# A change to a kernel

A Trainium2 kernel in raw Bass. Each change is traced through the code before it is run; then its result is given, and at the end why.

## The inputs

From the reference program:

~~~python
kernel_name = 'mk_vit_tower_d2_tok_img768_r4_dc9360'
~~~

The reference program's inputs, by name, type and shape:

~~~text
x: float32 [64, 3, 96, 96]
L0_tok_ln1_g: float32 [768]
L0_tok_ln1_b: float32 [768]
L0_tok_W: float32 [768, 192]
L0_tok_b: float32 [192]
L0_tok_ln2_g: float32 [192]
L0_tok_ln2_b: float32 [192]
L0_tok_cls_token: float32 [192]
L0_tok_pos_embed: float32 [1, 37, 192]
L0_attn_Wq: float32 [192, 256]
L0_attn_Wk: float32 [192, 256]
L0_attn_Wv: float32 [192, 256]
L0_attn_Wo: float32 [256, 192]
L0_attn_Wg: float32 [192, 192]
L0_ffn_phi: float32 [192, 64, 1]
L0_ffn_scale: float32 [1]
L0_ffn_w1: float32 [64, 192, 768]
L0_ffn_b1: float32 [64, 768]
L0_ffn_w2: float32 [64, 768, 192]
L0_ffn_b2: float32 [64, 192]
L1_attn_fc1_w: float32 [96, 192]
L1_attn_fc1_b: float32 [96]
L1_attn_convA_w: float32 [64, 96]
L1_attn_convA_b: float32 [64]
L1_attn_convB_w: float32 [96, 64]
L1_attn_convB_b: float32 [96]
L1_attn_qkv_w: float32 [288, 96]
L1_attn_qkv_b: float32 [288]
L1_attn_rpb: float32 [4, 9, 9]
L1_attn_proj_w: float32 [96, 96]
L1_attn_proj_b: float32 [96]
L1_attn_fc2_w: float32 [192, 96]
L1_attn_fc2_b: float32 [192]
L1_ffn_gate_w: float32 [8, 192]
L1_ffn_w13: float32 [8, 1024, 192]
L1_ffn_w2: float32 [8, 192, 512]
L1_ffn_norm_w: float32 [8, 192]
~~~

## The kernel

This version passes the check below. Parts that the changes do not touch are left out, as marked.

~~~python
from contextlib import ExitStack
import concourse.bass as bass
from concourse import mybir
from concourse.alu_op_type import AluOpType as ALU
import numpy as np
ACT = mybir.ActivationFunctionType
AX = mybir.AxisListType
F32 = mybir.dt.float32
I32 = mybir.dt.int32
B, C_IN, IMG, PATCH = 64, 3, 96, 16
NP_ = (IMG // PATCH) ** 2
S = NP_ + 1
# ... lines 13 to 16 left out
TP = GB * S
T = 22
# ... lines 19 to 27 left out
WN, CONV, NHN = 96, 64, 4
DN = WN // NHN
# ... lines 30 to 34 left out
VT = T + 4
VW = 32
PAIR = 2 * TP
EX, EH = 8, 512
# ... lines 39 to 49 left out
PACK_C = [("fc1", HALF, 2 * WN), ("conva", WN, CONV), ("convb", CONV, WN), ("wq", WN, WN), ("wk", WN, WN),
          ("wv", WN, WN), ("proj", NHN * VW, WN), ("fc2", WN, ED), ("bv", TP, WN), ("bfc2", TP, ED),
          ("bfc1", WN, 1), ("bconva", CONV, 1), ("bconvb", WN, 1), ("bq", WN, 1), ("bk", WN, 1), ("bproj", WN, 1),
          ("head", WN, NHN), ("router", HALF, 2 * EX), ("before", TP, TP), ("count", TP, SP_), ("number", TP, T), ("spare", SP_, NST), ("real", TP, T),
# ... lines 54 to 60 left out
def after(t, k):
    return not isinstance(t, int) or t >= k
def over_tiles(eng, stages, n, unroll=2, tail=0):
    lags = max(lag for lag, _ in stages)
    head = -(-(lags + 2) // unroll) * unroll
    stop = head + (n - tail - head) // unroll * unroll
    def turn(s):
        for lag, step in stages:
            if 0 <= s - lag < n:
                step(s - lag, (s - lag) % unroll)
    for s in range(head):
        turn(s)
    with eng.Fori(head, stop - unroll + 1, unroll) as i:
        for u in range(unroll):
            for lag, step in stages:
                step(i + (u - lag), (u - lag) % unroll)
    for s in range(stop, n + lags):
        turn(s)
def tower(nc, ins, rows_out, dbg=None, stop=99):
    with ExitStack() as ctx:
# ... lines 81 to 89 left out
        bank = [ctx.enter_context(nc.psum_tensor(f"bank{i}", [128, 512], F32)) for i in range(8)]
# ... lines 91 to 113 left out
        Cc = {name: of(cc, colC, name) for name in colC}
# ... lines 115 to 195 left out
        near = [sb(f"near{v}", [TP, NHN, KW]) for v in range(2)]
        bias = [sb(f"bias{v}", [TP, NHN, KW]) for v in range(4)]
        xg = sb("xg", [WN, XCOLS])
        kT = sb("kT", [WN, XCOLS])
        hp = [sb(f"hp{b}", [TP, 2, ED]) for b in range(2)]
        hpT = [sb(f"hpT{b}", [HALF, 2, PAIR]) for b in range(2)]
        fx = [sb(f"fx{b}", [WN, PAIR]) for b in range(2)]
        fa = [sb(f"fa{b}", [CONV, PAIR]) for b in range(2)]
        fs = [sb(f"fs{b}", [WN, PAIR]) for b in range(2)]
        vsrc = [sb(f"vsrc{b}", [WN, TP]) for b in range(2)]
        vn = [sb(f"vn{q}", [TP, NHN, VW]) for q in range(4)]
        vl = [sb(f"vl{i}", [TP, NHN, VW]) for i in range(3)]
        qx = [sb(f"qx{b}", [WN, NHN, TP]) for b in range(2)]
        nl = [sb(f"nl{q}", [TP, NHN, KW]) for q in range(4)]
        nm = [sb(f"nm{b}", [TP, NHN]) for b in range(2)]
        nn = [sb(f"nn{b}", [TP, NHN]) for b in range(2)]
        nsum = [sb(f"nsum{b}", [TP, NHN]) for b in range(2)]
        nr = [sb(f"nr{b}", [TP, NHN]) for b in range(2)]
        pTa = [sb(f"pTa{b}", [TP, NHN, 2, TP]) for b in range(2)]
        pTb = [sb(f"pTb{b}", [S, NHN, TP]) for b in range(2)]
        noT = [sb(f"noT{b}", [NHN * VW, TP]) for b in range(2)]
        nz = [sb(f"nz{b}", [WN, TP]) for b in range(2)]
# ... lines 218 to 276 left out
        s_fv = sem("value_source_copied")
        s_fV = sem("value_product")
        s_fVc = sem("values_stored")
        s_nQ = sem("query_product")
        s_nq = sem("queries_spread")
        s_nS = sem("near_scores")
# ... lines 283 to 288 left out
        s_nA = sem("near_av")
        s_nr = sem("near_reciprocal")
        s_nw = sem("near_weights_normalized")
        s_noc = sem("near_oT_copied")
# ... lines 293 to 396 left out
        def embed_sp(sp):
# ... lines 398 to 405 left out
            over_tiles(sp, [(0, load_x)], T, unroll=4)
            sp.dma_start(cb[:], ins["cb"]).then_inc(s_cbi, 16)
            sp.dma_start(cc[:], ins["cc"]).then_inc(s_cci, 16)
        def embed_pool(pool):
# ... lines 410 to 417 left out
            over_tiles(pool, [(0, gain)], T)
# ... lines 419 to 421 left out
        def h_norm_constants(dve, layer):
# ... lines 423 to 434 left out
            nc.vector.reciprocal(hrs[:], hsd[:]).then_inc(s_ln, 1)
        def attention_act(act):
# ... lines 437 to 449 left out
            def values(t, b):
# ... lines 451 to 455 left out
            over_tiles(act, [(0, copy_hT), (1, features), (1, values)], T)
        def embed_act(act):
# ... lines 458 to 468 left out
            over_tiles(act, [(0, std_x), (2, std_y)], T)
        def embed_dve(dve):
# ... lines 471 to 491 left out
            def shift(t, q):
                b = q % 2
                dve.wait_ge(s_xsd, t + 1)
                nc.vector.reciprocal(xrs[b][:], xsd[b][:]).then_inc(s_xrs, 1)
# ... lines 496 to 511 left out
            def norm_y(t, q):
                b = q % 2
                dve.wait_ge(s_ysd, t + 1)
                nc.vector.reciprocal(yrs[b][:], ysd[b][:]).then_inc(s_yrs, 1)
# ... lines 516 to 522 left out
            over_tiles(dve, [(0, stats_x), (1, shift), (2, bias_y), (3, norm_y), (4, stats_h)], T, unroll=4)
        def attention_dve(dve):
# ... lines 525 to 545 left out
            def normalize_out(t, b):
# ... lines 547 to 549 left out
                nc.vector.reciprocal(rden[b][:], den[b][:]).then_inc(s_bd, 1)
# ... lines 551 to 554 left out
            def residual(t, b):
# ... lines 556 to 561 left out
            over_tiles(dve, [(0, normalize), (3, mask), (2, feature), (4, residual), (3, normalize_out)], T)
        def embed_pe(pe):
# ... lines 564 to 580 left out
            over_tiles(pe, [(0, product)], T, unroll=4)
        def attention_pe(pe):
# ... lines 583 to 611 left out
            def values(t, b):
# ... lines 613 to 630 left out
            over_tiles(pe, [(0, transpose_h), (2, scores), (1, products), (3, project), (2, values)], T)
        def dispatch_act(act):
# ... lines 633 to 643 left out
            def exps(t, q):
# ... lines 645 to 658 left out
            over_tiles(act, [(0, copy_T), (1, exps), (3, store)], T, unroll=4)
        def dispatch_dve(dve):
# ... lines 661 to 663 left out
            nc.vector.reciprocal(phinv[:], phinv[:]).then_inc(s_ph, 1)
# ... lines 665 to 677 left out
            nc.vector.reciprocal(hnorm[:], hnorm[:]).then_inc(s_ph, 1)
# ... lines 679 to 698 left out
            def weights(t, q):
                b = q % 2
                dve.wait_ge(s_cce, t + 1)
                nc.vector.reciprocal(crec[b][:], csum[b][:]).then_inc(s_ccr, 1)
# ... lines 703 to 707 left out
                nc.vector.reciprocal(drec[b][:], dsum[b][:]).then_inc(s_cds, 1)
# ... lines 709 to 712 left out
            def spread(t, q):
# ... lines 714 to 718 left out
            over_tiles(dve, [(0, normalize), (3, spread), (1, maxima), (1, weights)], T, unroll=4)
        def dispatch_pe(pe):
# ... lines 721 to 734 left out
            def logits(t, q):
# ... lines 736 to 759 left out
            over_tiles(pe, [(1, logits), (0, transpose_x), (3, inputs), (2, transpose_d)], T, unroll=4)
        def experts_sp(sp):
            def load(p, q):
                if isinstance(p, int) and p == RING // 2:
# ... lines 764 to 774 left out
            over_tiles(sp, [(0, load), (RING, store)], NPAIR, unroll=RING)
        def experts_pool(pool):
# ... lines 777 to 782 left out
            over_tiles(pool, [(0, stage)], NPAIR, unroll=RING)
        def experts_act(act):
# ... lines 785 to 800 left out
            over_tiles(act, [(0, copy_h), (1, gelu), (2, output)], NPAIR, unroll=RING)
        def hidden_bank(b, part):
            return bank[2 * b + part][:, 0:HB // 2 * 128].rearrange("p (j k) -> p j k", j=HB // 2)
        def experts_dve(dve):
# ... lines 805 to 821 left out
            over_tiles(dve, [(0, copy_h), (1, bias)], NPAIR, unroll=RING)
        def experts_pe(pe):
# ... lines 824 to 841 left out
                if after(p, 1):
                    pe.wait_ge(s_db, p)
                for j in range(HB):
                    k = j % (HB // 2) * 128
                    last = nc.tensor.transpose(bank[4 + j // (HB // 2)][:, k:k + 128], eh[b][:, j, :], ident)
                last.then_inc(s_dt, 1)
            def output(p, q):
                b = q % 2
                pe.wait_ge(s_w2[q], 16 // RING * (p - q) + 16)
                pe.wait_ge(s_dg, p + 1)
                if after(p, 2):
                    pe.wait_ge(s_do, p - 1)
                for j in range(HB):
                    for e in range(2):
                        last = nc.tensor.matmul(bank[6 + b][e * B:(e + 1) * B, 0:ED], eg[b][:, j, e, :], w2s[q][:, e, j, :], start=(j == 0), stop=(j == HB - 1))
                last.then_inc(s_dy, 1)
            over_tiles(pe, [(0, hidden), (1, transposes), (2, output)], NPAIR, unroll=RING)
        def combine_sp(sp):
            for b in range(2):
                sp.wait_ge(s_eo[b], 16 * NPAIR // 2)
            def load(t, q):
                if after(t, 4):
                    sp.wait_ge(s_ey, t - 3)
                m = t * GB
                sp.dma_start(e1[q][0:NE], ys_of[:, bass.ds(m, 1), :]).then_inc(s_w1[q], 16)
                if not (isinstance(t, int) and t == T - 1):
                    sp.dma_start(e1[q][NE:2 * NE], ys_of[:, bass.ds(m + 1, 1), :]).then_inc(s_w1[q], 16)
                    sp.dma_start(e2[q][:], ys_of[:, bass.ds(m + 2, 1), :]).then_inc(s_w1[q], 16)
            over_tiles(sp, [(0, load)], T, unroll=4, tail=1)
        def combine_pool(pool):
            def bias(t, q):
                pool.wait_ge(s_w1[q], 12 * (t - q) + n_w1 + (48 if not (isinstance(t, int) and t == T - 1) else 16))
                nc.gpsimd.tensor_tensor(e1[q][:], e1[q][:], Bc["b2r"], ALU.add)
                nc.gpsimd.tensor_tensor(e2[q][:], e2[q][:], Bc["b2r"][0:NE], ALU.add).then_inc(s_eb, 1)
            over_tiles(pool, [(0, bias)], T, unroll=4, tail=1)
        def combine_act(act):
            def copy(t, b):
                act.wait_ge(s_eT, t + 1)
                if after(t, 2):
                    act.wait_ge(s_ey, t - 1)
                nc.scalar.copy(c1[b][:], bank[6][:, 0:TP]).then_inc(s_eTa, 1)
            over_tiles(act, [(0, copy)], T)
        def combine_dve(dve):
            def spread(t, b):
                if after(t, 2):
                    dve.wait_ge(s_eT, t - 1)
                nc.vector.tensor_tensor(cw[b][:], ce[:, t, :].unsqueeze(1).to_broadcast([TP, GB, NE]), image.unsqueeze(2).to_broadcast([TP, GB, NE]), ALU.mult).then_inc(s_ecw, 1)
            def copy(t, b):
                dve.wait_ge(s_eT, t + 1)
                if after(t, 2):
                    dve.wait_ge(s_ey, t - 1)
                nc.vector.tensor_copy(c2[b][:], bank[7][0:NE, 0:TP]).then_inc(s_eTd, 1)
            def residual(t, b):
                dve.wait_ge(s_ey, t + 1)
                nc.vector.tensor_tensor(h[:, t, :], h[:, t, :], bank[b][0:TP, 0:ED], ALU.add).then_inc(s_h, 1)
                dve.wait_ge(s_h, 2 * T + t + 1)
                nc.vector.bn_stats(hst[:, t, :], h[:, t, :]).then_inc(s_hst, 1)
            over_tiles(dve, [(0, spread), (1, copy), (2, residual)], T)
        def combine_pe(pe):
            pe.wait_ge(s_do, NPAIR)
            def transposes(t, q):
                b = q % 2
                pe.wait_ge(s_ecw, t + 1)
                if after(t, 1):
                    pe.wait_ge(s_eTa, t)
                    pe.wait_ge(s_eTd, t)
                spread = cw[b][:].rearrange("p g n -> p (g n)")
                nc.tensor.transpose(bank[6][:, 0:TP], spread[:, 0:128], ident[0:TP, 0:TP])
                nc.tensor.transpose(bank[7][0:NE, 0:TP], spread[:, 128:3 * NE], ident[0:TP, 0:TP]).then_inc(s_eT, 1)
            def product(t, q):
                b = q % 2
                pe.wait_ge(s_eTa, t + 1)
                pe.wait_ge(s_eTd, t + 1)
                pe.wait_ge(s_eb, t + 1)
                if after(t, 2):
                    pe.wait_ge(s_h, 2 * T + t - 1)
                nc.tensor.matmul(bank[b][0:TP, 0:ED], c1[b][:], e1[q][:], start=True, stop=False)
                nc.tensor.matmul(bank[b][0:TP, 0:ED], c2[b][:], e2[q][:], start=False, stop=True).then_inc(s_ey, 1)
            over_tiles(pe, [(0, transposes), (1, product)], T, unroll=4)
        def value_columns(j):
# ... lines 922 to 928 stand in the diff
            sp.dma_start(masks[:], ins["masks"]).then_inc(s_nin, 16)
            for v in range(2):
                sp.dma_start(near[v][:], ins["near"][v]).then_inc(s_nin, 16)
            for b in range(2):
                sp.dma_start(w13[b][:], ins["w13"][b]).then_inc(s_w13[b], 16)
                sp.dma_start(w2r[b][:], ins["w2r"][b]).then_inc(s_w2r[b], 16)
        def near_pool(pool):
            pool.wait_ge(s_ey, T)
            nc.gpsimd.memset(xg[:, 0:PADR * S], 0.0)
            nc.gpsimd.memset(xg[:, XCOLS - PADR * S:XCOLS], 0.0)
            nc.gpsimd.memset(kT[:, 0:PADR * S], 0.0)
            nc.gpsimd.memset(kT[:, XCOLS - PADR * S:XCOLS], 0.0)
            for v in vn + vl:
                last = nc.gpsimd.memset(v[:], 0.0)
            last.then_inc(s_pad, 1)
            def add_normalized(p, b):
                pool.wait_ge(s_hn, 2 * T + 2 * p + 2)
                nc.gpsimd.tensor_tensor(h[:, bass.ds(2 * p, 2), :], h[:, bass.ds(2 * p, 2), :], hp[b][:], ALU.add).then_inc(s_ha, 1)
            over_tiles(pool, [(0, add_normalized)], T // 2)
            pool.wait_ge(s_ha, T // 2)
            pool.wait_ge(s_fg, T // 2)
            def source(j):
                if after(j, 2):
                    pool.wait_ge(s_fV, j - 1)
                nc.gpsimd.tensor_copy(vsrc[j % 2 if isinstance(j, int) else source.b][:], xg[:, bass.ds(value_columns(j), TP)]).then_inc(s_fv, 1)
            def sources(t, q):
                source.b = q % 2
                for j in value_tiles(t):
                    source(j)
            def normalize_w(t, q):
                b = q % 2
                pool.wait_ge(s_nr, t + 1)
                nc.gpsimd.tensor_tensor(nl[q][:], nl[q][:], nr[b][:].unsqueeze(2).to_broadcast([TP, NHN, KW]), ALU.mult).then_inc(s_nw, 1)
            def residual(t, q):
                b = q % 2
# ... lines 964 to 969 stand in the diff
            def copy_T(p, b):
                act.wait_ge(s_hTr, 2 * T + p + 1)
                if after(p, 2):
                    act.wait_ge(s_f1, p - 1)
                nc.scalar.copy(hpT[b][:], bank[0][0:HALF, 0:2 * PAIR].rearrange("p (c q) -> p c q", c=2)).then_inc(s_hTc, 1)
            def conva(p, b):
                act.wait_ge(s_fA, p + 1)
                if after(p, 2):
                    act.wait_ge(s_fB, p - 1)
                nc.scalar.activation(fa[b][:], bank[2][0:CONV, 0:PAIR], ACT.Identity, bias=Cc["bconva"]).then_inc(s_fAc, 1)
            def gelu(p, b):
                act.wait_ge(s_fs, p + 1)
                nc.scalar.activation(xg[:, bass.ds(PADR * S + p * PAIR, PAIR)], fs[b][:], ACT.Gelu).then_inc(s_fg, 1)
            over_tiles(act, [(0, copy_T), (2, conva), (3, gelu)], T // 2)
        def near_dve(dve):
            h_norm_constants(dve, 2)
            dve.wait_ge(s_ln, 15)
            dve.wait_ge(s_cci, 16)
            dve.wait_ge(s_pad, 1)
            def normalize(p, b):
                if after(p, 2):
                    dve.wait_ge(s_hTr, 2 * T + p - 1)
                    dve.wait_ge(s_ha, p - 1)
                for i in range(2):
                    last = nc.vector.tensor_scalar(hp[b][:, i, :], h[:, 2 * p + i, :], hmean[:, bass.ds(2 * p + i, 1)], hrs[:, bass.ds(2 * p + i, 1)], ALU.subtract, ALU.mult)
                last.then_inc(s_hn, 2)
            def fc1(p, b):
                dve.wait_ge(s_f1, p + 1)
                if after(p, 2):
                    dve.wait_ge(s_fs, p - 1)
                    dve.wait_ge(s_fA, p - 1)
                nc.vector.tensor_scalar(fx[b][:], bank[1][0:WN, 0:PAIR], Cc["bfc1"], None, ALU.add).then_inc(s_f1c, 1)
            def convb(p, b):
                dve.wait_ge(s_fB, p + 1)
                if after(p, 2):
                    dve.wait_ge(s_fg, p - 1)
                nc.vector.scalar_tensor_tensor(out=fs[b][:], in0=bank[3][0:WN, 0:PAIR], scalar=Cc["bconvb"], in1=fx[b][:], op0=ALU.add, op1=ALU.add).then_inc(s_fs, 1)
            def keys(p, b):
                dve.wait_ge(s_fK, p + 1)
                nc.vector.tensor_scalar(kT[:, bass.ds(PADR * S + p * PAIR, PAIR)], bank[4][0:WN, 0:PAIR], Cc["bk"], None, ALU.add).then_inc(s_fKc, 1)
            over_tiles(dve, [(0, normalize), (3, convb), (1, fc1), (4, keys)], T // 2)
            dve.wait_ge(s_nin, 48)
            for v in range(4):
                last = nc.vector.tensor_tensor(bias[v][:], near[v == 3][:], masks[:, v, :].unsqueeze(1).to_broadcast([TP, NHN, KW]), ALU.add)
            last.then_inc(s_nb, 1)
            dve.wait_ge(s_nb, 1)
# ... lines 1016 to 1031 stand in the diff
                if after(t, 2):
                    dve.wait_ge(s_ne, t - 1)
                if after(t, 4):
                    dve.wait_ge(s_nT, t - 3)
                for head in range(NHN):
                    dve.wait_ge(s_nS, 4 * t + head + 1)
                    nc.vector.memset(tick[:, head:head + 1], 0.0)
                    nc.vector.tensor_tensor_reduce(nl[q][:, head, :], bank[1 + head % 2][0:TP, 0:KW], bias[v][:, head, :], 1.0, -3.0e38, ALU.add, ALU.max, nm[b][:, head:head + 1]).then_inc(s_nl, 1)
                dve.wait_ge(s_nl, 4 * t + 4)
                nc.vector.tensor_scalar(nn[b][:], nm[b][:], -1.0, None, ALU.mult).then_inc(s_nm, 1)
            def reciprocal(t, q):
                b = q % 2
                dve.wait_ge(s_ne, t + 1)
                if after(t, 2):
                    dve.wait_ge(s_nw, t - 1)
                nc.vector.reciprocal(nr[b][:], nsum[b][:]).then_inc(s_nr, 1)
            def copy_w(t, q):
                b = q % 2
                dve.wait_ge(s_nT, t + 1)
                if after(t, 2):
                    dve.wait_ge(s_nA, t - 1)
                nc.vector.tensor_copy(pTa[b][:, 2:4], bank[4][0:TP, 0:4 * TP].rearrange("p (h c q) -> p h c q", h=2, c=2)).then_inc(s_nTd, 1)
            def residual(t, q):
                b = q % 2
                dve.wait_ge(s_nF, t + 1)
                dve.wait_ge(s_nh2, t + 1)
# ... lines 1058 to 1064 stand in the diff
                act.wait_ge(s_nm, t + 1)
                if after(t, 2):
                    act.wait_ge(s_nr, t - 1)
                for head in range(NHN):
                    last = nc.scalar.activation(nl[q][:, head, :], nl[q][:, head, :], ACT.Exp, bias=nn[b][:, head:head + 1], accum_out=nsum[b][:, head:head + 1])
                last.then_inc(s_ne, 1)
            def copy_w(t, q):
                b = q % 2
                act.wait_ge(s_nT, t + 1)
                if after(t, 2):
                    act.wait_ge(s_nA, t - 1)
                nc.scalar.copy(pTa[b][:, 0:2], bank[3][0:TP, 0:4 * TP].rearrange("p (h c q) -> p h c q", h=2, c=2))
                nc.scalar.copy(pTb[b][:], bank[5][0:S, 0:4 * TP].rearrange("p (h q) -> p h q", h=NHN)).then_inc(s_nTa, 1)
            def copy_o(t, q):
                b = q % 2
                act.wait_ge(s_nA, t + 1)
                if after(t, 2):
                    act.wait_ge(s_nP, t - 1)
                nc.scalar.copy(noT[b][:], bank[6][:, 0:TP]).then_inc(s_noc, 1)
            def proj(t, q):
                b = q % 2
                act.wait_ge(s_nP, t + 1)
# ... lines 1087 to 1093 stand in the diff
            def transpose_h(p, b):
                pe.wait_ge(s_hn, 2 * T + 2 * p + 2)
                if after(p, 1):
                    pe.wait_ge(s_hTc, 2 * T + p)
                for c in range(2):
                    for i in range(2):
                        last = nc.tensor.transpose(bank[0][0:HALF, c * PAIR + i * TP:c * PAIR + (i + 1) * TP], hp[b][:, i, c * HALF:(c + 1) * HALF], ident[0:TP, 0:TP])
                last.then_inc(s_hTr, 1)
            def fc1(p, b):
                pe.wait_ge(s_hTc, 2 * T + p + 1)
                if after(p, 1):
                    pe.wait_ge(s_f1c, p)
                for c in range(2):
                    last = nc.tensor.matmul(bank[1][0:WN, 0:PAIR], Cc["fc1"][:, c * WN:(c + 1) * WN], hpT[b][:, c, :], start=(c == 0), stop=(c == 1))
                last.then_inc(s_f1, 1)
            def conva(p, b):
                pe.wait_ge(s_f1c, p + 1)
                if after(p, 1):
                    pe.wait_ge(s_fAc, p)
                nc.tensor.matmul(bank[2][0:CONV, 0:PAIR], Cc["conva"], fx[b][:], start=True, stop=True).then_inc(s_fA, 1)
            def convb(p, b):
                pe.wait_ge(s_fAc, p + 1)
                if after(p, 1):
                    pe.wait_ge(s_fs, p)
                nc.tensor.matmul(bank[3][0:WN, 0:PAIR], Cc["convb"], fa[b][:], start=True, stop=True).then_inc(s_fB, 1)
            def keys(p, b):
                pe.wait_ge(s_fg, p + 1)
                if after(p, 1):
                    pe.wait_ge(s_fKc, p)
                nc.tensor.matmul(bank[4][0:WN, 0:PAIR], Cc["wk"], xg[:, bass.ds(PADR * S + p * PAIR, PAIR)], start=True, stop=True).then_inc(s_fK, 1)
            over_tiles(pe, [(3, convb), (0, transpose_h), (1, fc1), (2, conva), (4, keys)], T // 2)
            pe.wait_ge(s_fKc, T // 2)
            pe.wait_ge(s_hTc, 2 * T + T // 2)
# ... lines 1127 to 1142 stand in the diff
                for head in heads:
                    if after(t, 1) or head >= 2:
                        pe.wait_ge(s_nl, 4 * t + head - 1)
                    nc.tensor.matmul(bank[1 + head % 2][0:TP, 0:KW], qx[q % 2][:, head, :], kT[:, bass.ds(first, KW)], start=True, stop=True).then_inc(s_nS, 1)
            def transpose_w(t, q):
                pe.wait_ge(s_nw, t + 1)
                if after(t, 1):
                    pe.wait_ge(s_nTa, t)
                    pe.wait_ge(s_nTd, t)
                for head in range(NHN):
                    for c in range(2):
                        k = (head % 2 * 2 + c) * TP
                        nc.tensor.transpose(bank[3 + head // 2][0:TP, k:k + TP], nl[q][:, head, c * TP:(c + 1) * TP], ident[0:TP, 0:TP])
                    last = nc.tensor.transpose(bank[5][0:S, head * TP:(head + 1) * TP], nl[q][:, head, 2 * TP:KW], ident[0:TP, 0:TP])
                last.then_inc(s_nT, 1)
            def values_out(t, q):
                b = q % 2
# ... lines 1160 to 1167 stand in the diff
                    for head in range(NHN):
                        p = pTa[b][:, head, i, :] if i < 2 else pTb[b][:, head, :]
                        v = tiles[i][:, head, :] if i < 2 else tiles[i][0:S, head, :]
                        last = nc.tensor.matmul(bank[6][head * VW:(head + 1) * VW, 0:TP], v, p, start=(i == 0), stop=(i == 2))
                last.then_inc(s_nA, 1)
            def proj(t, q):
                pe.wait_ge(s_noc, t + 1)
                if after(t, 1):
                    pe.wait_ge(s_h, 3 * T + t)
                nc.tensor.matmul(bank[7][0:WN, 0:TP], Cc["proj"], noT[q % 2][:], start=True, stop=True).then_inc(s_nP, 1)
            def fc2(t, q):
                pe.wait_ge(s_nz, t + 1)
                nc.tensor.matmul(bank[7][0:TP, 0:ED], nz[q % 2][:], Cc["fc2"], start=True, stop=True).then_inc(s_nF, 1)
            over_tiles(pe, [(0, query), (3, values), (1, lambda t, q: scores(t, q, (0, 1))), (5, proj),
                            (1, lambda t, q: scores(t, q, (2, 3))), (3, transpose_w), (5, fc2), (4, values_out)], T, unroll=4, tail=2)
        def route_act(act):
            h_std(act, 3)
            act.wait_ge(s_ph, 9 + 2)
            nc.scalar.activation(zrt[:], zsq[:], ACT.Sqrt, bias=eps6[:], scale=4.0).then_inc(s_hsd, 1)
            def copy_T(t, b):
                act.wait_ge(s_hTr, 5 * T // 2 + t + 1)
                if after(t, 2):
                    act.wait_ge(s_gl, t - 1)
                nc.scalar.copy(hnT[b][:], bank[0][0:HALF, 0:2 * TP].rearrange("p (c q) -> p c q", c=2)).then_inc(s_hTc, 1)
            over_tiles(act, [(0, copy_T)], T)
            act.wait_ge(s_rt, 1)
            nc.scalar.activation(wexp[:], wdif[:], ACT.Exp).then_inc(s_re, 1)
        def route_pe(pe):
            def transpose_h(t, b):
                pe.wait_ge(s_hn, 3 * T + t + 1)
                if after(t, 1):
                    pe.wait_ge(s_hTc, 5 * T // 2 + t)
                for c in range(2):
                    last = nc.tensor.transpose(bank[0][0:HALF, c * TP:(c + 1) * TP], hn[b][:, c * HALF:(c + 1) * HALF], ident[0:TP, 0:TP])
                last.then_inc(s_hTr, 1)
            def router(t, b):
                pe.wait_ge(s_hTc, 5 * T // 2 + t + 1)
                for c in range(2):
                    last = nc.tensor.matmul(bank[1][0:TP, bass.ds(t * EX, EX)], hnT[b][:, c, :], Cc["router"][:, c * EX:(c + 1) * EX], start=(c == 0), stop=(c == 1))
                last.then_inc(s_gl, 1)
            over_tiles(pe, [(0, transpose_h), (1, router)], T)
            pe.wait_ge(s_rt, 2)
            marks = hots[:].rearrange("p t e -> p (t e)")
            nc.tensor.matmul(bank[2][0:TP, 0:T * EX], Cc["before"], marks, start=True, stop=True)
            nc.tensor.matmul(bank[3][0:TP, 0:T * EX], ones[0:TP, 0:TP], marks, start=True, stop=True).then_inc(s_rp, 1)
            def slots(t, b):
                pe.wait_ge(s_oh, t + 1)
                for k in range(2):
                    last = nc.tensor.matmul(bank[4][0:SP_, 0:2 * NST], ohp[b][:, k, :], ohc[b][:, k, :], start=isinstance(t, int) and t == 0 and k == 0, stop=isinstance(t, int) and t == T - 1 and k == 1)
                last.then_inc(s_ohp, 1)
            over_tiles(pe, [(0, slots)], T, tail=1)
        def route_dve(dve):
            h_norm_constants(dve, 3)
            dve.wait_ge(s_ln, 20)
            nc.vector.memset(eps6[:], 1e-6)
            nc.vector.tensor_tensor(zsq[:], hvar[:], hrs[:], ALU.mult).then_inc(s_ph, 1)
            dve.wait_ge(s_ph, 9 + 1)
            nc.vector.tensor_tensor(zsq[:], zsq[:], hrs[:], ALU.mult).then_inc(s_ph, 1)
            dve.wait_ge(s_hsd, 5)
            nc.vector.reciprocal(zs[:], zrt[:]).then_inc(s_ph, 1)
            dve.wait_ge(s_ph, 9 + 3)
            nc.vector.scalar_tensor_tensor(out=zs[:], in0=zs[:], scalar=2.0, in1=hrs[:], op0=ALU.mult, op1=ALU.mult).then_inc(s_ph, 1)
            dve.wait_ge(s_ph, 9 + 4)
            def normalize(t, b):
                if after(t, 2):
                    dve.wait_ge(s_hTr, 5 * T // 2 + t - 1)
                nc.vector.tensor_scalar(hn[b][:], h[:, t, :], hmean[:, bass.ds(t, 1)], hrs[:, bass.ds(t, 1)], ALU.subtract, ALU.mult).then_inc(s_hn, 1)
                nc.vector.tensor_scalar(zk[:, t, :], h[:, t, :], hmean[:, bass.ds(t, 1)], zs[:, bass.ds(t, 1)], ALU.subtract, ALU.mult).then_inc(s_gz, 1)
            over_tiles(dve, [(0, normalize)], T)
            per_row = lambda a: a.unsqueeze(2).to_broadcast([TP, T, EX])
            index = Cc["count"][:, 0:EX].unsqueeze(1).to_broadcast([TP, T, EX])
            real = Cc["real"].unsqueeze(1).to_broadcast([TP, 2, T])
            dve.wait_ge(s_gl, T)
            logits = bank[1][0:TP, 0:T * EX].rearrange("p (t e) -> p t e", e=EX)
            r = 0
            for k in range(2):
                lg = lg2[:] if k else logits
                nc.vector.tensor_reduce(top[:, k, :], lg, AX.X, ALU.max).then_inc(s_r, 1)
                dve.wait_ge(s_r, r + 1)
                if k == 1:
# ... lines 1248 to 1257 left out
                if k == 0:
                    nc.vector.scalar_tensor_tensor(out=lg2[:], in0=hot[:, 0], scalar=-1e30, in1=logits, op0=ALU.mult, op1=ALU.add).then_inc(s_r, 1)
# ... lines 1260 to 1263 left out
            nc.vector.tensor_tensor(hots[:], hots[:], per_row(Cc["real"]), ALU.mult).then_inc(s_rt, 1)
# ... lines 1265 to 1301 left out
            nc.vector.reciprocal(wts[:, 0, :], wsum[:]).then_inc(s_r, 1)
# ... lines 1303 to 1307 left out
            def marks(t, b):
                if after(t, 2):
                    dve.wait_ge(s_ohp, t - 1)
                for k in range(2):
                    nc.vector.tensor_scalar(ohp[b][:, k, :], Cc["count"], prow[:, k, bass.ds(t, 1)], None, ALU.is_equal)
                    tile_of = (Cc["count"][:, 0:NST], col[:, k, bass.ds(t, 1)])
                    nc.vector.tensor_scalar(ohc[b][:, k, 0:NST], *tile_of, Cc["number"][:, bass.ds(t, 1)], ALU.is_equal, ALU.mult)
                    last = nc.vector.tensor_scalar(ohc[b][:, k, NST:2 * NST], *tile_of, wts[:, k, bass.ds(t, 1)], ALU.is_equal, ALU.mult)
                last.then_inc(s_oh, 1)
            over_tiles(dve, [(0, marks)], T)
            dve.wait_ge(s_ohp, T)
            number = bank[4][0:SP_, 0:NST]
            nc.vector.scalar_tensor_tensor(out=empty[:], in0=number, scalar=0.5, in1=Cc["spare"], op0=ALU.is_lt, op1=ALU.mult)
# ... lines 1321 to 1336 left out
            over_tiles(dve, [(0, own_rows)], T)
# ... lines 1338 to 1377 left out
        def routed_pe(pe):
# ... lines 1379 to 1410 left out
            over_tiles(pe, [(1, gate_up), (0, transposes), (1, outputs)], EX)
        def routed_act(act):
            def store_z(e, b):
                for g in range(2):
# ... lines 1415 to 1418 left out
                    nc.scalar.activation(zT[b][:, 0, g * HS:(g + 1) * HS], bank[0][0:HALF, 0:HS], ACT.Copy, scale=Cc["gain"][:, bass.ds(e, 1)]).then_inc(s_zc[0], 1)
# ... lines 1420 to 1432 left out
            over_tiles(act, [(1, silu), (0, store_z), (1, copy_y)], EX)
        def routed_dve(dve):
            def store_z(e, b):
                for g in range(2):
# ... lines 1437 to 1439 left out
                    nc.vector.tensor_scalar(zT[b][:, 1, g * HS:(g + 1) * HS], bank[1][0:HALF, 0:HS], Cc["gain"][:, bass.ds(e + EX, 1)], None, ALU.mult).then_inc(s_zc[1], 1)
# ... lines 1441 to 1454 left out
            over_tiles(dve, [(1, hidden), (0, store_z), (1, copy_y)], EX)
# ... lines 1456 to 1534 left out
def lay_out(i):
# ... lines 1536 to 1568 left out
    masks, near = np.zeros((TP, 4, KW), np.float32), np.zeros((2, TP, NHN, KW), np.float32)
    rpb = f["L1_attn_rpb"]
    for v, (q0, k0) in enumerate([(0, -PADR), (GB, GB - PADR), ((T - 2) * GB, (T - 2) * GB - PADR), ((T - 1) * GB, B - WIN)]):
# ... lines 1572 to 1576 left out
        if v in (1, 3):
            dr, dt = kr - qr[:, None] + WIN - 1, ktok[None] - tok[:, None] + WIN - 1
            ok = (dr >= 0) & (dr < 2 * WIN - 1) & (dt >= 0) & (dt < 2 * WIN - 1)
            for n in range(NHN):
                near[v // 2, :, n] = np.where(ok, rpb[n][np.where(ok, dr, 0), np.where(ok, dt, 0)], 0)
    qkv, bqkv = f["L1_attn_qkv_w"], f["L1_attn_qkv_b"]
    cc = pack_rows(PACK_C, {
        "fc1": chunks(f["L1_attn_fc1_w"].T), "conva": f["L1_attn_convA_w"].T, "convb": f["L1_attn_convB_w"].T,
        "wq": qkv[0:WN].T, "wk": qkv[WN:2 * WN].T, "wv": qkv[2 * WN:].T,
        "proj": np.pad(f["L1_attn_proj_w"].T.reshape(NHN, DN, WN), ((0, 0), (0, VW - DN), (0, 0))).reshape(NHN * VW, WN),
        "fc2": f["L1_attn_fc2_w"].T, "bv": rows(bqkv[2 * WN:], TP), "bfc2": rows(f["L1_attn_fc2_b"], TP),
        "bfc1": col(f["L1_attn_fc1_b"]), "bconva": col(f["L1_attn_convA_b"]), "bconvb": col(f["L1_attn_convB_b"]),
        "bq": col(bqkv[0:WN]), "bk": col(bqkv[WN:2 * WN]), "bproj": col(f["L1_attn_proj_b"]),
        "head": (np.arange(WN)[:, None] // DN == np.arange(NHN)[None, :]).astype(np.float32) * np.float32(DN ** -0.5),
# ... lines 1591 to 1619 left out
~~~

## The check

Each version is built for the chip and then run in the instruction-level simulator with its race detector on. The run must end, and the outputs must be finite and agree with the reference within bounds. A version can fail by a data race, a semaphore race, a deadlock, NaN or inf, wrong values, a read of memory that it has not written, or a refusal by the build. The simulator fills memory that was never written with NaN and refuses most reads of bytes that still belong to an earlier tile. The race detector takes semaphore waits and drains, with what follows from them, as order. Queue order serves between TensorE's matmuls and transposes, except in the row-tile case below; on another engine it does not order a compute instruction's write after an earlier compute instruction's read, whatever the distance. It also counts as data races, when nothing orders them, two engines on one PSUM bank and 32-partition quadrant, reads included; two matmuls from different row tiles of one tiling mode into one bank and quadrant; and two Pool instructions in which different Q7 cores both read or both write the same 16 partitions, the cores being counted from each operand's start partition. A wait on an engine's compute instruction covers its earlier compute instructions. Most reads of SBUF or PSUM bytes last written under another tensor's name are refused, padding included.

## Change 1, to the kernel above

~~~diff
--- before.py
+++ after.py
@@ -922,7 +922,7 @@
             return j * TP if not isinstance(j, int) or j <= T else (B - WIN + PADR) * S + (j - T - 1) * TP
         def value_tiles(t):
             if isinstance(t, int):
-                return {0: [0, 1, 2], T - 1: [T + 1, T + 2, T + 3]}.get(t, [t + 2])
+                return [T + 1, T + 2, T + 3] if t == T - 1 else [t + 2]
             return [t + 2]
         def near_sp(sp):
             sp.wait_ge(s_ey, T)
@@ -964,6 +964,8 @@
                 if after(t, 2):
                     pool.wait_ge(s_h, 3 * T + t - 1)
                 nc.gpsimd.tensor_tensor(h2[b][:], h[:, t, :], Cc["bfc2"], ALU.add).then_inc(s_nh2, 1)
+            for j in range(2):
+                source(j)
             over_tiles(pool, [(2, sources), (2, normalize_w), (5, residual)], T, unroll=4, tail=2)
         def near_act(act):
             h_std(act, 2)
@@ -1016,16 +1018,21 @@
             def spread(t, q):
                 b = q % 2
                 dve.wait_ge(s_nQ, t + 1)
+                if after(t, 3):
+                    dve.wait_ge(s_fV, t)
                 if after(t, 2):
                     dve.wait_ge(s_nS, 4 * t - 4)
                 nc.vector.scalar_tensor_tensor(out=qx[b][:], in0=bank[0][0:WN, 0:TP].unsqueeze(1).to_broadcast([WN, NHN, TP]), scalar=Cc["bq"], in1=Cc["head"].unsqueeze(2).to_broadcast([WN, NHN, TP]), op0=ALU.add, op1=ALU.mult).then_inc(s_nq, 1)
+            def value(j, dst):
+                dve.wait_ge(s_fV, j + 1)
+                nc.vector.tensor_tensor(dst[:, :, 0:DN], bank[0][0:TP, 128:128 + WN].rearrange("p (h d) -> p h d", h=NHN), Cc["bv"].rearrange("p (h d) -> p h d", h=NHN), ALU.add).then_inc(s_fVc, 1)
             def values(t, q):
+                if after(t, 2):
+                    dve.wait_ge(s_nA, t - 1)
                 for i, j in enumerate(value_tiles(t)):
-                    dst = vl[i] if isinstance(t, int) and t == T - 1 else vn[(q + 2 if len(value_tiles(t)) == 1 else j) % 4]
-                    dve.wait_ge(s_fV, j + 1)
-                    if after(j, 4):
-                        dve.wait_ge(s_nA, j - 3 if isinstance(j, int) and j <= T else t - 1)
-                    nc.vector.tensor_tensor(dst[:, :, 0:DN], bank[6][0:TP, 128:128 + WN].rearrange("p (h d) -> p h d", h=NHN), Cc["bv"].rearrange("p (h d) -> p h d", h=NHN), ALU.add).then_inc(s_fVc, 1)
+                    value(j, vl[i] if isinstance(t, int) and t == T - 1 else vn[(q + 2) % 4])
+            for j in range(2):
+                value(j, vn[j])
             def logits(t, q):
                 b = q % 2
                 v = {0: 0, T - 2: 2, T - 1: 3}.get(t, 1) if isinstance(t, int) else 1
@@ -1058,7 +1065,7 @@
                 nc.vector.tensor_tensor(h[:, t, :], bank[7][0:TP, 0:ED], h2[b][:], ALU.add).then_inc(s_h, 1)
                 dve.wait_ge(s_h, 3 * T + t + 1)
                 nc.vector.bn_stats(hst[:, t, :], h[:, t, :]).then_inc(s_hst, 1)
-            over_tiles(dve, [(0, spread), (2, reciprocal), (3, values), (1, logits), (3, copy_w), (5, residual)], T, unroll=4, tail=2)
+            over_tiles(dve, [(4, copy_w), (2, reciprocal), (1, logits), (3, values), (0, spread), (5, residual)], T, unroll=4, tail=2)
         def near_act2(act):
             def exps(t, q):
                 b = q % 2
@@ -1087,7 +1094,7 @@
                 if after(t, 2):
                     act.wait_ge(s_nF, t - 1)
                 nc.scalar.activation(nz[b][:], bank[7][0:WN, 0:TP], ACT.Identity, bias=Cc["bproj"]).then_inc(s_nz, 1)
-            over_tiles(act, [(5, copy_o), (5, proj), (1, exps), (3, copy_w)], T, unroll=4, tail=2)
+            over_tiles(act, [(5, copy_o), (4, copy_w), (5, proj), (1, exps)], T, unroll=4, tail=2)
         def near_pe(pe):
             pe.wait_ge(s_cci, 16)
             pe.wait_ge(s_h, 2 * T + T)
@@ -1127,16 +1134,21 @@
             def query(t, q):
                 if after(t, 1):
                     pe.wait_ge(s_nq, t)
+                if after(t, 4):
+                    pe.wait_ge(s_fVc, t - 1)
+                elif t == 0:
+                    pe.wait_ge(s_fVc, 2)
                 nc.tensor.matmul(bank[0][0:WN, 0:TP], Cc["wq"], xg[:, bass.ds(PADR * S + t * TP, TP)], start=True, stop=True).then_inc(s_nQ, 1)
+            def value(j, b):
+                pe.wait_ge(s_fv, j + 1)
+                if after(j, 1):
+                    pe.wait_ge(s_fVc, j)
+                nc.tensor.matmul(bank[0][0:TP, 128:128 + WN], vsrc[b][:], Cc["wv"], start=True, stop=True).then_inc(s_fV, 1)
             def values(t, q):
                 for j in value_tiles(t):
-                    pe.wait_ge(s_fv, j + 1)
-                    if after(j, 1):
-                        pe.wait_ge(s_fVc, j)
-                    if after(t, 2):
-                        pe.wait_ge(s_noc, t - 1)
-                    b = (j if isinstance(j, int) else q) % 2
-                    nc.tensor.matmul(bank[6][0:TP, 128:128 + WN], vsrc[b][:], Cc["wv"], start=True, stop=True).then_inc(s_fV, 1)
+                    value(j, (j if isinstance(j, int) else q) % 2)
+            for j in range(2):
+                value(j, j)
             def scores(t, q, heads):
                 first = (B - WIN + PADR) * S if isinstance(t, int) and t == T - 1 else t * TP
                 pe.wait_ge(s_nq, t + 1)
@@ -1160,8 +1172,7 @@
                 pe.wait_ge(s_nTa, t + 1)
                 pe.wait_ge(s_nTd, t + 1)
                 tiles = vl if isinstance(t, int) and t == T - 1 else [vn[(q + i) % 4] for i in range(3)]
-                made = VT if isinstance(t, int) and t >= T - 2 else t + 4
-                pe.wait_ge(s_fVc, made)
+                pe.wait_ge(s_fVc, VT if isinstance(t, int) and t == T - 1 else t + 3)
                 if after(t, 1):
                     pe.wait_ge(s_noc, t)
                 for i in range(3):
~~~

### Trace

1. The diff, hunk by hunk.
- `value_tiles`: t = 0 now gives [2], T-1 still gives three tiles.
- Pool: `source(0)` and `source(1)` are issued before the loop (vsrc, s_fv).
- DVE `spread`: new wait on s_fV from t = 3.
- DVE `values`: reads bank 0 columns 128:224 instead of bank 6. One s_nA wait per t, a prologue for j = 0 and 1, slots vn[(q + 2) % 4].
- DVE stage list: copy_w moves to lag 4, values go before spread.
- ACT stage list: copy_w moves to lag 4, exps last.
- PE `query`: new s_fVc waits.
- PE values: bank 0, no s_noc wait, a prologue of two.
- PE `values_out`: s_fVc count becomes t + 3, or VT at T-1.

2. Value counts. T = 22 and VT = 26. The prologue makes j = 0, 1. Tiles t = 0..20 make j = 2..22, and t = 21 makes 23, 24, 25. That is 26 in all, equal to VT. `values_out(t)` reads j = t, t+1, t+2, whose count is t + 3; t = 20 needs j = 22, count 23. The counts close.

3. Slots of vn. Could `value(j, ...)` overwrite a tile in use? j = t + 2 goes to slot (t + 2) % 4, last holding j = t - 2, whose last reader is `values_out(t-2)`. `dve.wait_ge(s_nA, t - 1)` covers it. At t = 0, 1 the slots 2 and 3 are fresh apart from the memset, which s_pad orders. At t = 21 the target is vl, filled once. Closed.

4. vsrc. `source(j)` waits `s_fV >= j - 1`, so the matmul of j-2 has finished before its buffer is rewritten. PE uses b = j % 2 or q % 2, and j = t + 2 has t's parity. Closed.

5. Prologue on bank 0. Earlier users are `transpose_h` and ACT's copy; `pe.wait_ge(s_hTc, 2 * T + T // 2)` precedes. value(1) waits s_fVc >= 1, and query(0) waits `s_fVc, 2`. Queries 1, 2, 3 follow no further value matmul, and each waits s_nq. Closed.

6. A matmul with start=True for values in the bank holding an unread query: does it destroy the query? The Trainium skill's PSUM page says first_mm clears bits of the bank's zero region, not data, and each of these products is one complete matmul. The query's columns 0:111 keep their data beside 128:224. Closed for values. The same page says two engines on one bank and quadrant collide even at disjoint columns, so every PE write to bank 0 must be ordered against both DVE reads.

7. Middle step s = 10. PE: query(10) waits s_nq >= 10 (spread(9) has read) and s_fVc >= 9 (value 8 has been read). Then values(7) writes j = 9, waiting s_fv >= 10 and s_fVc >= 9. DVE: values(7) waits s_fV >= 10 and reads; spread(10) waits s_nQ >= 11 and s_fV >= 10, so it starts after the write of j = 9. The next PE write is query(11), waiting s_nq >= 11 and s_fVc >= 10. Both reads are covered. At s = 3, spread(3) waits s_fV >= 3, which is j = 2, so the start is covered as well.

8. The end of the loop. Head is ceil(7/4)*4 = 8 and stop is 8 + (22-2-8)//4*4 = 20 for these lists; steps 20 to 26 are unrolled. Step 21 on PE: query(21), then values(18), j = 20, waiting s_fVc >= 20. On DVE at step 21: copy_w(17), reciprocal(19), logits(20), values(18) raising s_fVc to 21, then spread(21), then residual(16). spread(21) waits s_nQ >= 22, s_fV >= 21 and s_nS >= 80, then reads bank 0, partitions 0 to 95, and only on completion raises s_nq to 22.
Step 22 on PE: `if 0 <= s - lag < n` removes query, since 22 is not below n. The first item is values(19), j = 21, which writes bank 0, partitions 0 to 110. Its waits are `s_fv >= 22` and `s_fVc >= 21`. The latter is raised by the DVE instruction just before spread(21). In the steady state, query(s) supplied the s_nq wait that protected the preceding spread; here no query exists.

9. Does another wait order spread(21) before that matmul? PE waits at step 21, in order:
- query(21): s_nq >= 21, s_fVc >= 20.
- value 20: s_fv >= 21, s_fVc >= 20.
- scores(20): s_nq >= 21, s_nl up to 82, belonging to logits(20), ahead of spread(21).
- proj(16): s_noc >= 17, s_h >= 3T + 16, which is residual(15) in DVE step 20.
- transpose_w(18): s_nw >= 19, s_nTa >= 18, s_nTd >= 18; copy_w(17) is ahead of spread(21).
- fc2(16): s_nz >= 17.
- values_out(17): s_nTa and s_nTd >= 18, s_fVc >= 20, s_noc >= 17.
None names an instruction at or after spread(21). The wait of s_nq >= 22 is in scores(21), listed after values in step 22.

10. Indirect routes. s_fv >= 22 comes from Pool's source(21) in sources(19), Pool step 21. It waits s_fV >= 20; ahead of it stand normalize_w(18), waiting s_nr >= 19, and residual(15), waiting s_h >= 3T + 14. All are before spread(21) on DVE. ACT's proj(16) and copy_w(17) follow exps(19), whose s_nm >= 20 is from logits(19). No route remains. The PE write of j = 21 and the DVE read by spread(21) are unordered in one bank and shared quadrants.

11. Later values: j = 22 waits s_fVc >= 22, raised by DVE's value 21, after spread(21). The DVE queue covers it, so only j = 21 is exposed. Values 23 to 25 chain through s_fVc.

12. Deadlock? spread(t) needs value t-1, made by PE in step t after query(t); that needs value t-2 copied in DVE step t-1 and source(t-1), issued in Pool step t-1. The moved copy_w(t) is first in DVE step t+4; its s_nT came from PE step t+3, and values_out(t) follows in PE step t+4. In PE step t+3, transpose_w(t) needs copy_w(t-1), first in DVE step t+3. ACT's exps stand behind proj(s-5), whose PE product needs scores01(s-1), served by logits of the previous step. No cycle is found.

13. Semaphores touched have one incrementing engine each and only grow, so no ambiguous wait appears. Operands are legal: DVE reads one PSUM tensor and one SBUF tensor.

14. Weighing. The schedule completes and values would likely be right, but at step 22 the matmul of value 21 has no order against spread(21)'s read of bank 0. The missing order does not depend on timing, and a detector based on waits should report a PSUM race. The forecast is a data race between TensorE and the Vector engine on bank 0.

Verdict before the run: it fails with a data race (chance of passing: 6 in 100).

### Result

The version failed with a data race.

~~~text
PsumBankConflict: PSUM bank conflict (core 0): PE WRITE(bank0) and the earlier DVE READ(bank0) both use PSUM bank 0, partitions 0-31, and nothing orders them: the earlier instruction is DVE instruction #1422 and engine PE is only synchronized with DVE instructions through #1421.
Prior Instruction I-4609 : DVE TensorScalarPtr wait:S[near_scores]>=80 out=[dt.float32@qx1_set:[[444, 96], [1, 444]]] in=[dt.float32@bank0_set:[[512, 96], [0, 4], [1, 111]], dt.float32@cc_set+1219:[[1585, 96], [1, 1]], dt.float32@cc_set+1222:[[1585, 96], [1, 4], [0, 111]]] op0=AluOpType.add reverse0=False op1=AluOpType.mult reverse1=False apply_transpose=False is_tensor_scalar_addr=False is_scalar_tensor_tensor=True is_tensor_tensor_scan=False negate_second_output=False  update:S[queries_spread]++1
Current Instruction I-7455 :  PE Matmult wait:S[values_stored]>=21 out=[dt.float32@bank0_set+128:[[512, 111], [1, 96]]] in=[dt.float32@cc_set+544:[[1585, 96], [1, 96]], dt.float32@vsrc1_set:[[111, 96], [1, 111]]] start_tensor_calc=True stop_tensor_calc=True tile_size=(128, 128) tile_position=(0, 0)  update:S[value_product]++1
~~~

## Trying a fix

Step 8 found this fault. PE instruction I-7455, waiting `values_stored` >= 21, is value 21 in step 22; DVE I-4609 (#1422) is spread(21), one past the synchronized #1421. The repair must supply s_nq >= 22 where no query does: in PE `values` at t = T - 3.

~~~diff
--- before.py
+++ after.py
@@ -1146,4 +1146,6 @@
                 nc.tensor.matmul(bank[0][0:TP, 128:128 + WN], vsrc[b][:], Cc["wv"], start=True, stop=True).then_inc(s_fV, 1)
             def values(t, q):
+                if isinstance(t, int) and t == T - 3:
+                    pe.wait_ge(s_nq, T)
                 for j in value_tiles(t):
                     value(j, (j if isinstance(j, int) else q) % 2)
~~~

With T = 22 the new wait holds value 21 until spread(21) has read bank 0. That spread needs query(21), value 20 and scores(19), all issued by PE before step 22, so no cycle is added. Step 22 is unrolled, so t = 19 is an integer there. Values 22 to 25 chain through s_fVc. The remaining risk is a fault hidden in steps 22 to 26 or the next phase, which looks small. Chance of passing: 90 in 100.

The patched version passed the check.

The run confirms that the patched version passes the check, though not on a chip. The patch cures the fault: the matmul of value 21 now comes after the read by spread(21). It gives up only that unsafe overlap, since scores(21), next in the stage list, already waits for the same count. Listing spread ahead of values on DVE would also order the pair; no run tested that.

## Why change 1 failed

The deciding rule is that of the check and of the Trainium skill's PSUM page: two engines on one bank and 32-partition quadrant must be ordered, even at disjoint columns. Before the change the value products went to `bank[6]`. Only query wrote bank 0 in this loop, and its own wait on s_nq covered the preceding spread, so the steps after the last query held no write to bank 0.

A chip would be exposed too. The PSUM page reports `PSUM_COLLISION` and wrong read data when such accesses overlap. The overlap in this kernel on a chip was not run.

The trace in hindsight. Steps 8 to 10 decided the case and hold: they follow the waits into the unrolled end of the loop and find no route from the last spread to the next value product. The pass of the patched version supports steps 11 and 12: no further pair is reported, and no deadlock appears once the wait is added. No deciding step rested on left-out lines.

To carry over. When a second product moves into a PSUM bank whose reader is awaited only through the first product's stage, check the drain steps of the pipeline, where that stage no longer runs and its wait disappears with it.
